# Macaron block: routed expert FFN, linear attention, second routed expert FFN

A Trainium2 kernel in Tile, and a series of changes to it. Each change is traced through the code, then its result is given.

The kernel runs two sequences of 2048 rows through a routed FFN, linear attention and a second routed FFN. Gating chooses one of four experts per row, and GpSimd scatters each row with an indirect DMA into a per-expert region of the DRAM table `tab[f, b]`; `plan` turns the counts into start rows, and the SP queue loads 19 slots of 128 rows per pass and sequence back into `toks`. Scatters and zero fills of one table form a group with no dependencies among themselves, and each load carries manual `Sync` edges to the writes listed in `waits`. PE, Activation and DVE follow the written order given by the sorted `items` list, while short-lived matrix results rotate through PSUM tags such as `m` with `bufs=2`. All other ordering comes from Tile's tracking of the tiles.

## The reference

~~~python
import numpy as np
import jax
import jax.numpy as jnp
def _softmax(x, axis=-1):
    return jax.nn.softmax(x, axis=axis)
def _gelu(x):
    return jax.nn.gelu(x, approximate=True)
def _silu(x):
    return jax.nn.silu(x)
def _sigmoid(x):
    return jax.nn.sigmoid(x)
def _layernorm(x, axis=-1, eps=1e-05):
    m = jnp.mean(x, axis=axis, keepdims=True)
    v = jnp.var(x, axis=axis, keepdims=True)
    return (x - m) / jnp.sqrt(v + eps)
def _scatter_add(tgt, idx, src, axis=0):
    return tgt.at[idx].add(src)
def _segment_sum(src, seg, n):
    return jax.ops.segment_sum(src, seg, n)
kernel_name = 'mk_macaron_d1_jaxref_r8_aeec90'
def setup_inputs(seed: int=0):
    np.random.seed(seed)
    _w = jnp.asarray
    def _L0_attn_setup():
        import jax, jax.numpy as jnp
        import numpy as np
        B, L, D, P = (4, 512, 128, 32)
        EPS = 1e-08
        def _feature_map(x):
            return jax.nn.elu(x) + 1.0
        key = jax.random.key(seed)
        kx, kq, kk, kv, kp = jax.random.split(key, 5)
        x = jax.random.normal(kx, (B, L, D), dtype=jnp.float32)
        scale = 1.0 / np.sqrt(D)
        Wq = jax.random.uniform(kq, (D, D), jnp.float32, -scale, scale)
        Wk = jax.random.uniform(kk, (D, D), jnp.float32, -scale, scale)
        Wv = jax.random.uniform(kv, (D, D), jnp.float32, -scale, scale)
        g = jax.random.normal(kp, (D, P), dtype=jnp.float32)
        proj, _ = jnp.linalg.qr(g, mode='reduced')
        return {'x': x, 'Wq': Wq, 'Wk': Wk, 'Wv': Wv, 'proj': proj}
    _L0_attn_in = _L0_attn_setup()
    def _L0_ffn_setup():
        import jax, jax.numpy as jnp
        import numpy as np
        D_MODEL = 128
        D_FF = 512
        N_EXPERTS = 4
        key = jax.random.key(seed)
        ks = jax.random.split(key, 8)
        s_in = 1.0 / np.sqrt(D_MODEL)
        s_ff = 1.0 / np.sqrt(D_FF)
        x = jax.random.normal(ks[0], (4, 256, D_MODEL), dtype=jnp.float32)
        W1 = jax.random.uniform(ks[1], (N_EXPERTS, D_MODEL, D_FF), jnp.float32, -s_in, s_in)
        b1 = jax.random.uniform(ks[2], (N_EXPERTS, D_FF), jnp.float32, -s_in, s_in)
        W2 = jax.random.uniform(ks[3], (N_EXPERTS, D_FF, D_MODEL), jnp.float32, -s_ff, s_ff)
        b2 = jax.random.uniform(ks[4], (N_EXPERTS, D_MODEL), jnp.float32, -s_ff, s_ff)
        Wg = jax.random.uniform(ks[5], (D_MODEL, N_EXPERTS), jnp.float32, -s_in, s_in)
        bg = jax.random.uniform(ks[6], (N_EXPERTS,), jnp.float32, -s_in, s_in)
        return {'x': x, 'W1': W1, 'b1': b1, 'W2': W2, 'b2': b2, 'Wg': Wg, 'bg': bg}
    _L0_ffn_in = _L0_ffn_setup()
    _d = {'L0_attn_x': _L0_attn_in['x'], 'L0_attn_Wq': _L0_attn_in['Wq'], 'L0_attn_Wk': _L0_attn_in['Wk'], 'L0_attn_Wv': _L0_attn_in['Wv'], 'L0_attn_proj': _L0_attn_in['proj'], 'L0_ffn_W1': _L0_ffn_in['W1'], 'L0_ffn_b1': _L0_ffn_in['b1'], 'L0_ffn_W2': _L0_ffn_in['W2'], 'L0_ffn_b2': _L0_ffn_in['b2'], 'L0_ffn_Wg': _L0_ffn_in['Wg'], 'L0_ffn_bg': _L0_ffn_in['bg']}
    _x0 = _d['L0_attn_x']
    _d['L0_attn_x'] = jax.random.normal(jax.random.fold_in(jax.random.key(seed), 1), (2, 2048, 128), dtype=_x0.dtype)
    del _x0
    return _d
def reference(L0_attn_x, L0_attn_Wq, L0_attn_Wk, L0_attn_Wv, L0_attn_proj, L0_ffn_W1, L0_ffn_b1, L0_ffn_W2, L0_ffn_b2, L0_ffn_Wg, L0_ffn_bg):
    def _L0_attn_ref(x, Wq, Wk, Wv, proj):
        import jax, jax.numpy as jnp
        import numpy as np
        B, L, D, P = (4, 512, 128, 32)
        EPS = 1e-08
        def _feature_map(x):
            return jax.nn.elu(x) + 1.0
        q = jnp.einsum('bld,ed->ble', x, Wq)
        k = jnp.einsum('bld,ed->ble', x, Wk)
        v = jnp.einsum('bld,ed->ble', x, Wv)
        q_prime = _feature_map(q @ proj)
        k_prime = _feature_map(k @ proj)
        kv = jnp.einsum('blp,bld->bpd', k_prime, v)
        num = jnp.einsum('blp,bpd->bld', q_prime, kv)
        z = 1.0 / (jnp.sum(q_prime, axis=-1, keepdims=True) + EPS)
        return num * z
    def _L0_ffn_ref(x, W1, b1, W2, b2, Wg, bg):
        import jax, jax.numpy as jnp
        import numpy as np
        D_MODEL = 128
        D_FF = 512
        N_EXPERTS = 4
        gate_logits = jnp.einsum('bld,de->ble', x, Wg) + bg
        idx = jnp.argmax(jax.nn.softmax(gate_logits, axis=-1), axis=-1)
        h = jnp.einsum('bld,edf->belf', x, W1) + b1[None, :, None, :]
        h = jax.nn.gelu(h, approximate=False)
        y = jnp.einsum('belf,efd->beld', h, W2) + b2[None, :, None, :]
        onehot = jax.nn.one_hot(idx, N_EXPERTS, dtype=x.dtype)
        out = jnp.einsum('beld,ble->bld', y, onehot)
        return out
    x = L0_attn_x
    x = x + 0.5 * _L0_ffn_ref(_layernorm(x, axis=-1), L0_ffn_W1, L0_ffn_b1, L0_ffn_W2, L0_ffn_b2, L0_ffn_Wg, L0_ffn_bg)
    x = x + _L0_attn_ref(_layernorm(x, axis=-1), L0_attn_Wq, L0_attn_Wk, L0_attn_Wv, L0_attn_proj)
    x = x + 0.5 * _L0_ffn_ref(_layernorm(x, axis=-1), L0_ffn_W1, L0_ffn_b1, L0_ffn_W2, L0_ffn_b2, L0_ffn_Wg, L0_ffn_bg)
    return x
_drawn_inputs = setup_inputs
def setup_inputs(seed=0):
    import zlib
    import numpy as np
    out = dict(_drawn_inputs(seed))
    spreads = {}
    factors = {}
    for name, (base, spread) in spreads.items():
        noise = np.random.default_rng([zlib.crc32(name.encode()), seed]).standard_normal(out[name].shape)
        drawn = base * np.exp(spread * noise) if base else spread * noise
        out[name] = jnp.asarray(drawn.astype(out[name].dtype))
    for name, factor in factors.items():
        out[name] = (out[name] * factor).astype(out[name].dtype)
    return out
~~~

## The kernel

This version passes the check below.

~~~python
from collections import defaultdict
from contextlib import ExitStack
import concourse.bass as bass
import concourse.tile as tile
from concourse import mybir
from concourse.bass import ts
from concourse.masks import make_identity
from concourse._compat import with_exitstack
F32 = mybir.dt.float32
I32 = mybir.dt.int32
U32 = mybir.dt.uint32
AF = mybir.ActivationFunctionType
ALU = mybir.AluOpType
AX = mybir.AxisListType
ET = mybir.EngineType
LN_EPS = 1e-5
Z_EPS = 1e-8
NO_ROW = 65536.0
@with_exitstack
def macaron_kernel(
    ctx: ExitStack,
    tc: tile.TileContext,
    x: bass.AP,
    Wq: bass.AP,
    Wk: bass.AP,
    Wv: bass.AP,
    proj: bass.AP,
    W1: bass.AP,
    b1: bass.AP,
    W2: bass.AP,
    b2: bass.AP,
    Wg: bass.AP,
    bg: bass.AP,
    out: bass.AP,
):
    nc = tc.nc
    B, L, D = x.shape
    E, _, FF = W1.shape
    PR = proj.shape[1]
    P = 128
    NFC = FF // P
    NT = L // P
    NS = NT + E - 1
    CAP = L + P
    ZROW = E * CAP
    NROWS = ZROW + P
    RW = 132
    NM, RSTD, ONE, TID = D, D + 1, D + 2, D + 3
    WW = FF + FF + D
    KG = PR + E
    VG = D + E + 1
    assert D == P and E == 4 and PR * 4 == P and L % (8 * P) == 0
    xgroups = [[4, 4, 8], [8, 8]]
    sgroups = {(0, 0): [5, 7, 7], (0, 1): [6, 5, 5, 3], (1, 0): [8, 8, 3], (1, 1): [5, 8, 6]}
    stages = {
        (0, 0): [(2, 1), (3, 3)],
        (0, 1): [(2, 4)],
        (1, 0): [(3, 3)],
        (1, 1): [(2, 1), (4, 3)],
    }
    ctx.enter_context(
        tc.manual_schedule(engines={ET.PE, ET.Activation, ET.DVE})
    )
    const = ctx.enter_context(tc.tile_pool(name="const", bufs=1))
    work = ctx.enter_context(tc.tile_pool(name="work", bufs=3))
    ps_h = ctx.enter_context(tc.tile_pool(name="ps_h", bufs=2, space=bass.MemoryType.PSUM))
    ps_y = ctx.enter_context(tc.tile_pool(name="ps_y", bufs=1, space=bass.MemoryType.PSUM))
    ps_t = ctx.enter_context(tc.tile_pool(name="ps_t", bufs=2, space=bass.MemoryType.PSUM))
    ps_m = ctx.enter_context(tc.tile_pool(name="ps_m", bufs=2, space=bass.MemoryType.PSUM))
    ps_k = ctx.enter_context(tc.tile_pool(name="ps_k", bufs=1, space=bass.MemoryType.PSUM))
    dram = ctx.enter_context(tc.tile_pool(name="dram", bufs=1, space=bass.MemoryType.DRAM))
    def fixed(shape, name, dtype=F32):
        return const.tile(shape, dtype, tag=name, name=name)
    x0 = [
        [fixed([P, n, RW], f"x0_{b}_{u}") for u, n in enumerate(xgroups[b])] for b in range(B)
    ]
    x0_at = {}
    for b in range(B):
        at = 0
        for u, n in enumerate(xgroups[b]):
            x0_at[b, u] = at
            at += n * P
    def load_x(b, u, eng):
        n, at = xgroups[b][u], x0_at[b, u]
        rows = x[b, at : at + n * P, :].rearrange("(p g) d -> p g d", g=n)
        for g in range(0, n, 4):
            eng.dma_start(x0[b][u][:, g : g + 4, :D], rows[:, g : g + 4, :])
    wall = fixed([P, E, WW], "wall")
    w1 = fixed([P, E, FF], "w1")
    wg = fixed([P, E], "wg")
    b1r = fixed([1, E, FF], "b1r")
    bgb = fixed([P, E], "bgb")
    wqkv = fixed([P, 3, D], "wqkv")
    pr_sb = fixed([P, PR], "pr_sb")
    load_x(0, 0, nc.sync)
    nc.scalar.dma_start(wg, Wg)
    nc.scalar.dma_start(bgb, bg.partition_broadcast(P))
    load_x(0, 1, nc.scalar)
    load_x(0, 2, nc.sync)
    nc.scalar.dma_start(w1, W1.rearrange("e d f -> d e f"))
    nc.sync.dma_start(
        wall[:, :, FF : 2 * FF], W2.rearrange("e (p c) d -> p e (c d)", c=NFC)
    )
    nc.scalar.dma_start(b1r, b1.unsqueeze(0))
    nc.scalar.dma_start(wall[:, :, 2 * FF :], b2.partition_broadcast(P))
    for u in range(len(xgroups[1])):
        load_x(1, u, nc.sync)
    for i, w in enumerate((Wq, Wk, Wv)):
        nc.scalar.dma_start(wqkv[:, i, :], w)
    nc.scalar.dma_start(pr_sb, proj)
    ident = fixed([P, P], "ident")
    make_identity(nc, ident)
    neg_half = fixed([P, 8], "neg_half")
    nc.gpsimd.memset(neg_half, -0.5)
    tid_i = fixed([P, B * NT], "tid_i", I32)
    c = 0
    for b in range(B):
        for u, n in enumerate(xgroups[b]):
            nc.gpsimd.iota(
                tid_i[:, c : c + n], pattern=[[1, n]], base=b * L + x0_at[b, u] - int(NO_ROW),
                channel_multiplier=n,
            )
            nc.gpsimd.memset(x0[b][u][:, :, ONE : ONE + 1], 1.0)
            nc.gpsimd.tensor_copy(x0[b][u][:, :, TID : TID + 1], tid_i[:, c : c + n].unsqueeze(2))
            c += n
    ones = fixed([P, P], "ones")
    nc.gpsimd.memset(ones, 1.0)
    tri = fixed([P, P], "tri")
    nc.gpsimd.affine_select(
        tri, ones, pattern=[[1, P]], base=0, channel_multiplier=-1,
        compare_op=ALU.is_gt, fill=0.0,
    )
    rank = fixed([P, 8, E], "rank")
    base = fixed([P, E], "base")
    region = fixed([1, E], "region")
    for e in range(E):
        nc.vector.memset(rank[:, :, e], float(E - e))
        nc.vector.memset(base[:, e : e + 1], float(e * CAP - 1))
        nc.vector.memset(region[:, e : e + 1], float(e * CAP))
    keep = {}
    for n in sorted({n for b in range(B) for n in xgroups[b] + sgroups[0, b]}):
        keep[n] = fixed([P, E, n], f"keep{n}")
        nc.vector.memset(keep[n], 1.0)
        nc.vector.memset(keep[n][:, :, 0:1], 0.0)
    zero = fixed([P, RW], "zero")
    nc.vector.memset(zero, 0.0)
    full_i = fixed([1, 2, E, NT], "full_i", I32)
    nc.gpsimd.iota(full_i[:, 0], pattern=[[0, E], [P, NT]], base=0, channel_multiplier=0)
    nc.gpsimd.iota(full_i[:, 1], pattern=[[0, E], [P, NT]], base=P - 1, channel_multiplier=0)
    full = fixed([1, 2, E, NT], "full")
    nc.gpsimd.tensor_copy(full, full_i)
    slot_i = fixed([1, NS, E], "slot_i", I32)
    nc.gpsimd.iota(slot_i, pattern=[[1, NS], [0, E]], base=0, channel_multiplier=0)
    slot = fixed([1, NS, E], "slot")
    nc.gpsimd.tensor_copy(slot, slot_i)
    slotrow = fixed([1, NS], "slotrow")
    nc.gpsimd.tensor_scalar(slotrow, slot[:, :, 0], float(P), 0.0, ALU.mult, ALU.add)
    jump = fixed([1, E], "jump")
    nc.vector.memset(jump, float(CAP))
    nc.vector.memset(jump[:, E - 1 : E], float(4 * ZROW))
    NXB = 3
    xnb = [fixed([P, 4, D], f"xnb{i}") for i in range(NXB)]
    for t in xnb:
        nc.vector.memset(t[:, :, D - 1 : D], 1.0)
    kvb = [fixed([P, 4, VG], f"kvb{b}") for b in range(B)]
    for b in range(B):
        nc.vector.memset(kvb[b], 0.0)
        for j in range(4):
            nc.vector.memset(kvb[b][j * PR : (j + 1) * PR, j, VG - 1 : VG], 1.0)
    tab = {
        (f, b): dram.tile([NROWS, RW], F32, tag=f"tab{f}{b}", name=f"tab_{f}_{b}")
        for f in range(2) for b in range(B)
    }
    wgc = fixed([P, E], "wgc")
    shift = fixed([P, P], "shift")
    e_last = fixed([1, P], "e_last")
    last = D - 1
    identr = fixed([P, 4, PR], "identr")
    wkg = fixed([P, KG], "wkg")
    wq_sb = fixed([P, PR], "wq_sb")
    wvg = fixed([P, D + E], "wvg")
    def gate_weights():
        pm = ps_m.tile([P, E], F32, tag="m", name="pm")
        nc.tensor.matmul(pm, ones, wg, start=True, stop=True)
        nc.vector.scalar_tensor_tensor(wgc, pm, -1.0 / D, wg, ALU.mult, ALU.add)
    def weight_constants():
        nc.vector.tensor_copy(shift, ident)
        nc.vector.tensor_scalar(
            shift[:, :last], shift[:, :last], ident[:, last:], 0.0, ALU.subtract, ALU.add
        )
        nc.vector.memset(shift[:, last:], 0.0)
        nc.vector.memset(e_last, 0.0)
        nc.vector.memset(e_last[:, last:], 1.0)
    def expert_weights(e):
        pw = ps_t.tile([P, FF], F32, tag="t", name=f"pw1_{e}")
        nc.tensor.matmul(pw, shift, w1[:, e, :], start=True, stop=False)
        nc.tensor.matmul(pw, e_last, b1r[:, e, :], start=False, stop=True)
        nc.scalar.copy(
            wall[:, e, :FF].rearrange("p (c k) -> p c k", k=P),
            pw.rearrange("p (k c) -> p c k", c=NFC),
        )
        nc.gpsimd.tensor_scalar(
            wall[:, e, 2 * FF :], wall[:, e, 2 * FF :], 0.5, 0.0, ALU.mult, ALU.add
        )
    def attention_weights():
        pa = ps_m.tile([P, 2, PR], F32, tag="m", name="pa")
        for i in range(2):
            nc.tensor.matmul(pa[:, i, :], wqkv[:, i, :], pr_sb, start=True, stop=True)
        nc.vector.tensor_copy(wq_sb, pa[:, 0, :])
        nc.vector.tensor_copy(wkg[:, :PR], pa[:, 1, :])
        nc.vector.tensor_copy(wkg[:, PR:], wgc)
        pv = ps_m.tile([P, D + E], F32, tag="m", name="pv")
        nc.tensor.transpose(pv[:, :D], wqkv[:, 2, :], ident)
        nc.tensor.matmul(pv[:, D:], wqkv[:, 2, :], wgc, start=True, stop=True)
        nc.vector.tensor_copy(wvg, pv)
        one = work.tile([P, PR], F32, tag="identr1", name="identr1", bufs=1)
        nc.vector.tensor_reduce(one, ident.rearrange("p (j m) -> p m j", m=PR), AX.X, ALU.add)
        nc.vector.tensor_copy(identr, one.unsqueeze(1).to_broadcast([P, 4, PR]))
    def stats(mv, tiles, g, name):
        st = work.tile([P, 6], F32, tag="st", name=f"st_{name}", bufs=4)
        nc.vector.bn_stats(st, tiles[:, g, :D])
        nc.vector.bn_aggr(mv[:, g, :], st)
    def finish_stats(mv, rstd, n, name):
        ve = work.tile([P, 8], F32, tag="ve", name=f"ve_{name}")
        nc.vector.tensor_scalar_add(ve[:, :n], mv[:, :n, 1], LN_EPS)
        nc.gpsimd.tensor_tensor(rstd, ve[:, :n], neg_half[:, :n], ALU.pow)
        return ve
    def to_features(dst, tiles, name):
        n = len(tiles)
        px = ps_t.tile([P, 4, P], F32, tag="t", name=f"px_{name}")
        for g, t in enumerate(tiles):
            nc.tensor.transpose(px[:, g, :], t, ident)
        nc.scalar.copy(dst, px[:, :n, :])
    scatters = defaultdict(list)
    loads = defaultdict(list)
    counted = {}
    def first_max(lg, n, name):
        mx = work.tile([P, 8], F32, tag="mx", name=f"mx_{name}")
        nc.vector.tensor_reduce(mx[:, :n], lg, AX.X, ALU.max)
        top = work.tile([P, 8, E], F32, tag="top", name=f"top_{name}")
        nc.vector.tensor_tensor(
            top[:, :n, :], lg, mx[:, :n].unsqueeze(2).to_broadcast([P, n, E]), ALU.is_equal
        )
        nc.vector.tensor_mul(top[:, :n, :], top[:, :n, :], rank[:, :n, :])
        first = work.tile([P, 8], F32, tag="first", name=f"first_{name}")
        nc.vector.tensor_reduce(first[:, :n], top[:, :n, :], AX.X, ALU.max)
        oh = work.tile([P, E, n], F32, tag=f"oh{n}", name=f"oh_{name}")
        nc.vector.tensor_tensor(
            oh.rearrange("p e g -> p g e"), top[:, :n, :],
            first[:, :n].unsqueeze(2).to_broadcast([P, n, E]), ALU.is_equal,
        )
        return oh
    def count(f, b, oh, n, name):
        row = work.tile([P, E], F32, tag="row", name=f"row_{name}")
        nc.vector.tensor_reduce(row, oh, AX.X, ALU.add)
        pp = ps_m.tile([P, E], F32, tag="m", name=f"pp_{name}")
        before = counted.get((f, b))
        if before is not None:
            nc.tensor.matmul(pp, ones, before, start=True, stop=False)
        nc.tensor.matmul(pp, tri, row, start=before is None, stop=True)
        if before is None:
            counted[f, b] = row
        else:
            cum = work.tile([P, E], F32, tag="cum", name=f"cum_{name}")
            nc.vector.tensor_add(cum, before, row)
            counted[f, b] = cum
        inc = work.tile([P, E, n], F32, tag=f"inc{n}", name=f"inc_{name}")
        nc.vector.tensor_tensor_scan(
            inc.rearrange("p e g -> p (e g)"), keep[n].rearrange("p e g -> p (e g)"),
            oh.rearrange("p e g -> p (e g)"), 0.0, ALU.mult, ALU.add,
        )
        return pp, inc
    def scatter(f, b, xg, oh, pp, inc, n, name):
        start = work.tile([P, E], F32, tag="start", name=f"start_{name}")
        nc.vector.tensor_add(start, pp, base)
        nc.vector.tensor_tensor(inc, inc, start.unsqueeze(2).to_broadcast([P, E, n]), ALU.add)
        nc.vector.tensor_mul(inc, inc, oh)
        pos = work.tile([P, 8], F32, tag="pos", name=f"pos_{name}")
        nc.vector.tensor_reduce(pos[:, :n], inc.rearrange("p e g -> p g e"), AX.X, ALU.add)
        idx = work.tile([P, 8], U32, tag="idx", name=f"idx_{name}")
        if f:
            nc.vector.scalar_tensor_tensor(
                pos[:, :n], xg[:, :, ONE], -NO_ROW, pos[:, :n], ALU.mult, ALU.add
            )
            nc.vector.tensor_scalar_add(idx[:, :n], pos[:, :n], NO_ROW)
        else:
            nc.vector.tensor_copy(idx[:, :n], pos[:, :n])
        made = []
        for g in range(n):
            s = nc.gpsimd.indirect_dma_start(
                tab[f, b], bass.IndirectOffsetOnAxis(ap=idx[:, g : g + 1], axis=0),
                xg[:, g, :], None, bounds_check=NROWS - 1, oob_is_err=False,
            )
            made.append(in_table(f, b, s))
        scatters[f, b].append(made)
    def in_table(f, b, s):
        key = f"rows_{f}_{b}"
        tc.declare_no_dep(s.ins, group=key, reason="distinct rows")
        tc.add_to_no_dep_group(key, s.ins)
        for ld in loads[f, b]:
            tc.declare_no_dep(s.ins, ld.ins.name, reason="distinct rows")
        return s
    taken, experts, toks = {}, {}, {}
    def plan(f, b, i):
        ngroups, upto = stages[f, b][i]
        q0 = stages[f, b][i - 1][1] if i else 0
        final = i == len(stages[f, b]) - 1
        K = sum(sgroups[f, b][q0:upto])
        name = f"{f}_{b}_{i}"
        pt = ps_m.tile([P, E], F32, tag="m", name=f"pt_{name}")
        nc.tensor.matmul(pt, ones, counted[f, b], start=True, stop=True)
        n = work.tile([1, E], F32, tag="n", name=f"n_{name}")
        nc.vector.tensor_copy(n, pt[:1, :])
        ri = fixed([1, K + E], f"ri_{name}", I32)
        if final:
            nc.vector.tensor_add(ri[:, K:], n, region)
        more = work.tile([1, E, NT], F32, tag="more", name=f"more_{name}")
        nc.vector.tensor_tensor(
            more, n.unsqueeze(2).to_broadcast([1, E, NT]), full[:, 0 if final else 1], ALU.is_gt
        )
        cnt = work.tile([1, E], F32, tag="cnt", name=f"cnt_{name}")
        nc.vector.tensor_reduce(cnt, more, AX.X, ALU.add)
        jmp, first = jump, 0.0
        if i:
            t = taken[f, b]
            nc.vector.tensor_sub(cnt, cnt, t)
            jmp = work.tile([1, E], F32, tag="jmp", name=f"jmp_{name}")
            nc.vector.tensor_copy(jmp[:, E - 1 :], jump[:, E - 1 :])
            nc.vector.tensor_sub(jmp[:, : E - 1], t[:, 1:], t[:, : E - 1])
            nc.vector.scalar_tensor_tensor(
                jmp[:, : E - 1], jmp[:, : E - 1], float(P), jump[:, : E - 1], ALU.mult, ALU.add
            )
            first = work.tile([1, 1], F32, tag="first1", name=f"first1_{name}")
            nc.vector.tensor_scalar_mul(first, t[:, 0:1], float(P))
        end = work.tile([1, E], F32, tag="end", name=f"end_{name}")
        nc.vector.tensor_tensor_scan(end, ones[:1, :E], cnt, 0.0, ALU.mult, ALU.add)
        past = work.tile([1, NS, E], F32, tag="past", name=f"past_{name}")
        nc.vector.tensor_tensor(
            past[:, :K, :], slot[:, :K, :], end.unsqueeze(1).to_broadcast([1, K, E]), ALU.is_ge
        )
        ex = work.tile([1, NS], F32, tag="ex", name=f"ex_{name}")
        nc.vector.tensor_reduce(ex[:, :K], past[:, :K, : E - 1], AX.X, ALU.add)
        ei = fixed([1, K], f"ei_{name}", I32)
        nc.vector.tensor_scalar_mul(ei, ex[:, :K], float(WW))
        step = work.tile([1, E], F32, tag="step", name=f"step_{name}")
        nc.vector.scalar_tensor_tensor(step, cnt, -float(P), jmp, ALU.mult, ALU.add)
        nc.vector.tensor_mul(
            past[:, :K, :], past[:, :K, :], step.unsqueeze(1).to_broadcast([1, K, E])
        )
        at = work.tile([1, NS], F32, tag="at", name=f"at_{name}")
        nc.vector.tensor_reduce(at[:, :K], past[:, :K, :], AX.X, ALU.add)
        nc.vector.tensor_add(at[:, :K], at[:, :K], slotrow[:, :K])
        nc.vector.tensor_scalar(ri[:, :K], at[:, :K], first, float(ZROW), ALU.add, ALU.min)
        if not final:
            t = fixed([1, E], f"taken_{name}")
            nc.vector.tensor_sub(t, cnt, end)
            nc.vector.tensor_scalar(t, t, float(K), 0.0, ALU.add, ALU.max)
            nc.vector.tensor_tensor(t, t, cnt, ALU.min)
            taken[f, b] = t
        why = "worked out from counts that add up to the sequence's length"
        _, rows = nc.values_load_multi_w_load_instructions(
            ri[:, : K + E * final], engines=[ET.SP], min_val=0, max_val=ZROW,
            skip_runtime_bounds_check_because=why,
        )
        _, exps = nc.values_load_multi_w_load_instructions(
            ei, engines=[ET.Activation], min_val=0, max_val=(E - 1) * WW,
            skip_runtime_bounds_check_because=why,
        )
        experts.setdefault((f, b), []).extend(exps)
        waits = [s for made in scatters[f, b][:ngroups] for s in made]
        if final:
            waits.append(in_table(f, b, nc.sync.dma_start(tab[f, b][ZROW:, :], zero)))
            for e in range(E):
                s = nc.sync.dma_start(tab[f, b][bass.ds(rows[K + e], P), :], zero)
                waits.append(in_table(f, b, s))
        at = 0
        for q in range(q0, upto):
            m = sgroups[f, b][q]
            tg = toks[f, b, q] = fixed([P, m, RW], f"tok_{f}_{b}_{q}")
            for g in range(m):
                ld = nc.sync.dma_start(tg[:, g, :], tab[f, b][bass.ds(rows[at], P), :])
                loads[f, b].append(ld)
                at += 1
                for s in waits:
                    tc.add_manual_dep(
                        ld.ins, s.ins.name,
                        mybir.DependencyInfo(mybir.DependencyClass.Sync, mybir.DependencyReason.DATA),
                        reason="rows of the table",
                    )
    place = []
    for f in range(2):
        for b in range(B):
            j = 0
            for q, m in enumerate(sgroups[f, b]):
                for g in range(m):
                    place.append((f, b, q, g, j))
                    j += 1
            assert j == NS
    first_slot = {}
    for s, (f, b, q, g, j) in enumerate(place):
        first_slot.setdefault((f, b, q), s)
    xT, wst, hid, chunks = {}, {}, {}, [0]
    def chunk_norm(f, b, q, g0):
        m = min(4, sgroups[f, b][q] - g0)
        tg, xn = toks[f, b, q], xnb[chunks[0] % NXB]
        chunks[0] += 1
        xT[f, b, q, g0] = xn
        for g in range(m):
            t = tg[:, g0 + g, :]
            nc.vector.tensor_scalar(
                xn[:, g, :last], t[:, :last], t[:, RSTD : RSTD + 1], t[:, NM : NM + 1],
                ALU.mult, ALU.add,
            )
    def chunk_features(f, b, q, g0):
        m = min(4, sgroups[f, b][q] - g0)
        xn = xT[f, b, q, g0]
        t = work.tile([P, 4, P], F32, tag="xnT", name=f"xnT_{f}_{b}_{q}_{g0}")
        to_features(t[:, :m, :], [xn[:, g, :] for g in range(m)], f"s{f}_{b}_{q}_{g0}")
        xT[f, b, q, g0] = t
    def stage_weights(s):
        f, b, q, g, j = place[s]
        t = wst[s] = work.tile([P, WW], F32, tag="wst", name=f"wst_{s}", bufs=4)
        nc.scalar.copy(
            t, wall.rearrange("p e w -> p (e w)")[:, bass.ds(experts[f, b][j], WW)]
        )
    def up(s):
        f, b, q, g, j = place[s]
        xnT = xT[f, b, q, g - g % 4]
        ph = ps_h.tile([P, NFC, P], F32, tag="h", name=f"ph_{s}")
        for c in range(NFC):
            nc.tensor.matmul(
                ph[:, c, :], wst[s][:, ts(c, P)], xnT[:, g % 4, :], start=True, stop=True
            )
        hid[s] = work.tile([P, NFC, P], F32, tag="hT", name=f"hT_{s}")
        nc.scalar.activation(hid[s], ph, AF.Gelu)
    def down(s):
        f, b, q, g, j = place[s]
        tg, w, h = toks[f, b, q], wst.pop(s), hid.pop(s)
        xb = work.tile([P, D], F32, tag="xb", name=f"xb_{s}")
        nc.gpsimd.tensor_tensor(xb, tg[:, g, :D], w[:, 2 * FF :], ALU.add)
        py = ps_y.tile([P, D], F32, tag="y", name=f"py_{s}")
        for c in range(NFC):
            nc.tensor.matmul(
                py, h[:, c, :], w[:, FF + c * D : FF + (c + 1) * D],
                start=(c == 0), stop=(c == NFC - 1),
            )
        nc.vector.scalar_tensor_tensor(tg[:, g, :D], py, 0.5, xb, ALU.mult, ALU.add)
    oidx = {}
    def write_out(s):
        f, b, q, g, j = place[s]
        tg = toks[f, b, q]
        if (b, q) not in oidx:
            m = sgroups[f, b][q]
            oidx[b, q] = fixed([P, m], f"oidx_{b}_{q}", U32)
            nc.vector.tensor_scalar_add(oidx[b, q], tg[:, :, TID], NO_ROW)
        o = nc.gpsimd.indirect_dma_start(
            out.rearrange("b l d -> (b l) d"),
            bass.IndirectOffsetOnAxis(ap=oidx[b, q][:, g : g + 1], axis=0),
            tg[:, g, :D], None, bounds_check=B * L - 1, oob_is_err=False,
        )
        tc.declare_no_dep(o.ins, group="out", reason="distinct rows")
        tc.add_to_no_dep_group("out", o.ins)
    pre = {}
    def x_stats(b, u):
        n, xg = xgroups[b][u], x0[b][u]
        mv = work.tile([P, 8, 2], F32, tag="mvx", name=f"mvx{b}_{u}")
        for g in range(n):
            stats(mv, xg, g, f"x{b}_{u}_{g}")
        pre[b, u] = mv
    def x_rstd(b, u):
        n, xg, mv = xgroups[b][u], x0[b][u], pre[b, u]
        finish_stats(mv, xg[:, :, RSTD], n, f"x{b}_{u}")
    def x_features(b, u, g0):
        n, xg = xgroups[b][u], x0[b][u]
        m = min(4, n - g0)
        if g0 == 0:
            pre[b, u, "T"] = work.tile([P, 8, P], F32, tag="xT8", name=f"xT_{b}_{u}", bufs=2)
        to_features(
            pre[b, u, "T"][:, g0 : g0 + m, :], [xg[:, g0 + g, :D] for g in range(m)],
            f"x{b}_{u}_{g0}",
        )
    def x_logits(b, u):
        n, xT_ = xgroups[b][u], pre.pop((b, u, "T"))
        pg = ps_m.tile([P, 8, E], F32, tag="m", name=f"pg_{b}_{u}")
        for g in range(n):
            nc.tensor.matmul(pg[:, g, :], xT_[:, g, :], wgc, start=True, stop=True)
        rstd = x0[b][u][:, :, RSTD]
        lg = pre[b, u, "lg"] = work.tile([P, 8, E], F32, tag="lg", name=f"lg_x{b}_{u}")
        nc.vector.tensor_tensor(
            lg[:, :n, :], pg[:, :n, :], rstd.unsqueeze(2).to_broadcast([P, n, E]), ALU.mult
        )
    def x_choose(b, u):
        n, xg, lg, mv = xgroups[b][u], x0[b][u], pre.pop((b, u, "lg")), pre.pop((b, u))
        name = f"x{b}_{u}"
        rstd = xg[:, :, RSTD]
        nc.vector.tensor_tensor(
            lg[:, :n, :], lg[:, :n, :], bgb.unsqueeze(1).to_broadcast([P, n, E]), ALU.add
        )
        oh = first_max(lg[:, :n, :], n, name)
        pp, inc = count(0, b, oh, n, name)
        nc.vector.scalar_tensor_tensor(
            xg[:, :, NM], mv[:, :n, 0], -1.0, rstd, ALU.mult, ALU.mult
        )
        scatter(0, b, xg, oh, pp, inc, n, name)
    att, kx, seen = {}, {}, defaultdict(int)
    def att_stats(b, q, g):
        if g == 0:
            att[b, q, "mv"] = work.tile([P, 8, 2], F32, tag="mva", name=f"mva{b}_{q}", bufs=2)
        stats(att[b, q, "mv"], toks[0, b, q], g, f"a{b}_{q}_{g}")
    def att_rstd(b, q):
        n, tg, mv = sgroups[0, b][q], toks[0, b, q], att[b, q, "mv"]
        rstd = fixed([P, n], f"rstda_{b}_{q}")
        ve = finish_stats(mv, rstd, n, f"a{b}_{q}")
        att[b, q, "rstd"], att[b, q, "ve"] = rstd, ve
    def att_norm(b, q):
        n, tg, mv = sgroups[0, b][q], toks[0, b, q], att.pop((b, q, "mv"))
        rstd, ve = att.pop((b, q, "rstd")), att.pop((b, q, "ve"))
        std = att[b, q, "std"] = fixed([P, n], f"std_{b}_{q}")
        nc.vector.tensor_mul(std, ve[:, :n], rstd)
        nc.vector.tensor_mul(rstd, rstd, tg[:, :, ONE])
        xn = att[b, q, "xn"] = work.tile([P, 8, D], F32, tag="xna", name=f"xna_{b}_{q}", bufs=2)
        for g in range(n):
            nc.vector.tensor_scalar(
                xn[:, g, :], tg[:, g, :D], mv[:, g, 0:1], rstd[:, g : g + 1],
                ALU.subtract, ALU.mult,
            )
    def att_features(b, q, g0):
        n, xn = sgroups[0, b][q], att[b, q, "xn"]
        m = min(4, n - g0)
        if g0 == 0:
            att[b, q, "xT"] = work.tile([P, 8, P], F32, tag="xTa", name=f"xTa_{b}_{q}", bufs=2)
        to_features(
            att[b, q, "xT"][:, g0 : g0 + m, :], [xn[:, g0 + g, :] for g in range(m)],
            f"a{b}_{q}_{g0}",
        )
    def att_keys(b, q):
        n, xT_ = sgroups[0, b][q], att[b, q, "xT"]
        both = ps_m.tile([P, 512], F32, tag="m", name=f"pkq_{b}_{q}")
        pk = both[:, : 7 * KG].rearrange("p (g k) -> p g k", k=KG)
        for g in range(n):
            nc.tensor.matmul(pk[:, g, :], xT_[:, g, :], wkg, start=True, stop=True)
        att[b, q, "pk"] = pk
        att[b, q, "pq"] = both[:, 7 * KG : 7 * KG + 2 * P].rearrange("p (c k) -> p c k", k=P)
    def att_queries(b, q):
        n, xT_ = sgroups[0, b][q], att.pop((b, q, "xT"))
        pq = att[b, q, "pq"]
        for g in range(n):
            c, j = divmod(g, 4)
            nc.tensor.matmul(
                pq[j * PR : (j + 1) * PR, c, :], wq_sb, xT_[:, g, :], start=True, stop=True
            )
    def parts(b, q):
        n = sgroups[0, b][q]
        out = [(P, 0, n // 4)] if n >= 4 else []
        if n % 4:
            out.append((n % 4 * PR, n // 4, n // 4 + 1))
        return out
    def att_exp(b, q):
        n, pk, pq = sgroups[0, b][q], att[b, q, "pk"], att[b, q, "pq"]
        ek = work.tile([P, 8, PR], F32, tag="ek", name=f"ek_{b}_{q}", bufs=2)
        eq = work.tile([P, 2, P], F32, tag="eq", name=f"eq_{b}_{q}", bufs=2)
        nc.vector.tensor_scalar_min(ek[:, :n, :], pk[:, :n, :PR], 0.0)
        for r, c0, c1 in parts(b, q):
            nc.vector.tensor_scalar_min(eq[:r, c0:c1, :], pq[:r, c0:c1, :], 0.0)
        nc.scalar.activation(ek[:, :n, :], ek[:, :n, :], AF.Exp)
        for r, c0, c1 in parts(b, q):
            nc.scalar.activation(eq[:r, c0:c1, :], eq[:r, c0:c1, :], AF.Exp)
        att[b, q, "ek"], att[b, q, "eq"] = ek, eq
    def att_maps(b, q):
        n, pk, pq = sgroups[0, b][q], att.pop((b, q, "pk")), att.pop((b, q, "pq"))
        ek, eq = att.pop((b, q, "ek")), att.pop((b, q, "eq"))
        kf = att[b, q, "kf"] = work.tile([P, 8, PR], F32, tag="kf", name=f"kf_{b}_{q}", bufs=2)
        nc.vector.scalar_tensor_tensor(
            kf[:, :n, :], pk[:, :n, :PR], 0.0, ek[:, :n, :], ALU.max, ALU.add
        )
        g1 = att[b, q, "g1"] = fixed([P, n, E], f"g1_{b}_{q}")
        std = att.pop((b, q, "std"))
        nc.vector.tensor_tensor(
            g1, pk[:, :n, PR:], std.unsqueeze(2).to_broadcast([P, n, E]), ALU.mult
        )
        qf = att[b, q, "qf"] = fixed([P, 2, P], f"qf_{b}_{q}")
        for r, c0, c1 in parts(b, q):
            nc.vector.scalar_tensor_tensor(
                qf[:r, c0:c1, :], pq[:r, c0:c1, :], 0.0, eq[:r, c0:c1, :], ALU.max, ALU.add
            )
    def att_sum(b, q):
        n, xn, kf = sgroups[0, b][q], att.pop((b, q, "xn")), att.pop((b, q, "kf"))
        if q == 0:
            kx[b] = ps_k.tile([P, D], F32, tag="k", name=f"kx_{b}")
        for g in range(n):
            t = seen[b]
            j = t % 4
            nc.tensor.matmul(
                kx[b][j * PR : (j + 1) * PR, :], kf[:, g, :], xn[:, g, :],
                start=(t < 4), stop=(t + 4 >= NS),
            )
            seen[b] += 1
    def kv_a(b):
        t = att[b, "kxs"] = work.tile([P, D], F32, tag="kxs", name=f"kxs_{b}", bufs=1)
        nc.vector.tensor_copy(t, kx.pop(b))
    def kv_b(b):
        pr = ps_m.tile([P, P], F32, tag="m", name=f"pr_{b}")
        nc.tensor.matmul(
            pr, att.pop((b, "kxs")), identr.rearrange("p j m -> p (j m)"), start=True, stop=True
        )
        t = att[b, "kxr"] = work.tile([P, P], F32, tag="kxr", name=f"kxr_{b}", bufs=1)
        nc.vector.tensor_copy(t, pr)
    def kv_c(b):
        pkv = ps_m.tile([P, D + E], F32, tag="m", name=f"pkv_{b}")
        nc.tensor.matmul(pkv, att.pop((b, "kxr")), wvg, start=True, stop=True)
        for j in range(4):
            r = slice(j * PR, (j + 1) * PR)
            if j % 2:
                nc.scalar.copy(kvb[b][r, j, : D + E], pkv[r, :])
            else:
                nc.vector.tensor_copy(kvb[b][r, j, : D + E], pkv[r, :])
    def attend(b, q, g0):
        n, tg = sgroups[0, b][q], toks[0, b, q]
        m = min(2, n - g0)
        c, j = divmod(g0, 4)
        rows = min(4, n - 4 * c) * PR
        pn = ps_m.tile([P, 2, VG], F32, tag="m", name=f"pn_{b}_{q}_{g0}")
        nc.tensor.matmul(
            pn[:, :m, :], att[b, q, "qf"][:rows, c, :], kvb[b][:rows, j : j + m, :],
            start=True, stop=True,
        )
        z = work.tile([P, 2], F32, tag="z", name=f"z_{b}_{q}_{g0}")
        nc.vector.tensor_scalar_add(z[:, :m], pn[:, :m, VG - 1], Z_EPS)
        nc.vector.reciprocal(z[:, :m], z[:, :m])
        if g0 == 0:
            att[b, q, "lg"] = work.tile([P, 8, E], F32, tag="lg2", name=f"lg2_{b}_{q}", bufs=2)
            att[b, q, "mv2"] = work.tile([P, 8, 2], F32, tag="mv2", name=f"mv2_{b}_{q}", bufs=2)
        nc.vector.tensor_tensor(
            att[b, q, "lg"][:, g0 : g0 + m, :], pn[:, :m, D : D + E],
            z[:, :m].unsqueeze(2).to_broadcast([P, m, E]), ALU.mult,
        )
        for i in range(m):
            t = tg[:, g0 + i, :D]
            nc.vector.scalar_tensor_tensor(t, pn[:, i, :D], z[:, i : i + 1], t, ALU.mult, ALU.add)
        for i in range(m):
            stats(att[b, q, "mv2"], tg, g0 + i, f"n{b}_{q}_{g0 + i}")
    def s_rstd(b, q):
        n, tg, mv = sgroups[0, b][q], toks[0, b, q], att[b, q, "mv2"]
        finish_stats(mv, tg[:, :, RSTD], n, f"n{b}_{q}")
        lg, g1 = att[b, q, "lg"], att.pop((b, q, "g1"))
        nc.vector.tensor_tensor(lg[:, :n, :], lg[:, :n, :], g1, ALU.add)
    def s_choose(b, q):
        n, tg, mv, lg = sgroups[0, b][q], toks[0, b, q], att.pop((b, q, "mv2")), att.pop((b, q, "lg"))
        name = f"s{b}_{q}"
        rstd = tg[:, :, RSTD]
        nc.vector.tensor_tensor(
            lg[:, :n, :], lg[:, :n, :], rstd.unsqueeze(2).to_broadcast([P, n, E]), ALU.mult
        )
        nc.vector.tensor_tensor(
            lg[:, :n, :], lg[:, :n, :], bgb.unsqueeze(1).to_broadcast([P, n, E]), ALU.add
        )
        oh = first_max(lg[:, :n, :], n, name)
        nc.vector.tensor_mul(oh, oh, tg[:, :, ONE].unsqueeze(1).to_broadcast([P, E, n]))
        pp, inc = count(1, b, oh, n, name)
        nc.vector.scalar_tensor_tensor(
            tg[:, :, NM], mv[:, :n, 0], -1.0, rstd, ALU.mult, ALU.mult
        )
        scatter(1, b, tg, oh, pp, inc, n, name)
    items = []
    def at(t, fn, *args):
        items.append((t, len(items), fn, args))
    def gate_x(b, u, t, d):
        n = xgroups[b][u]
        at(t, x_stats, b, u)
        at(t + d, x_rstd, b, u)
        for g0 in range(0, n, 4):
            at(t + d + g0 * d / 8, x_features, b, u, g0)
        at(t + 2 * d, x_logits, b, u)
        at(t + 3 * d, x_choose, b, u)
    at(-20, gate_weights)
    for u in range(3):
        gate_x(0, u, -19 + 2 * u, 0.8)
        if u == 1:
            at(-19 + 2 * u + 3, plan, 0, 0, 0)
    at(-12.5, weight_constants)
    for e in range(E):
        at(-12 + 0.1 * e, expert_weights, e)
    at(-11, plan, 0, 0, 1)
    at(-10, attention_weights)
    gate_x(1, 0, 0.7, 1.5)
    gate_x(1, 1, 5.7, 1.5)
    at(13.2, plan, 0, 1, 0)
    for s, (f, b, q, g, j) in enumerate(place):
        if g % 4 == 0:
            at(s - 2.4, chunk_norm, f, b, q, g)
            at(s - 1.4, chunk_features, f, b, q, g)
        at(s - 1.45, stage_weights, s)
        at(s, up, s)
        at(s + 1.5, down, s)
        if f == 0:
            at(s + 1.7, att_stats, b, q, g)
        elif b == 1:
            at(s + 1.9, write_out, s)
        elif j < 8:
            at(s + 1.9, write_out, s)
        else:
            at(NS * 3 + 2 + (j - 8) / 2, write_out, s)
    for b in range(B):
        for q, n in enumerate(sgroups[0, b]):
            s = first_slot[0, b, q] + n - 1
            at(s + 1.75, att_rstd, b, q)
            at(s + 2.6, att_norm, b, q)
            for g0 in range(0, n, 4):
                at(s + 3.3 + g0 / 8, att_features, b, q, g0)
            at(s + 4.6, att_keys, b, q)
            at(s + 4.7, att_queries, b, q)
            at(s + 4.8, att_exp, b, q)
            at(s + 5.6, att_maps, b, q)
            at(s + 6.3, att_sum, b, q)
        at(s + 6.4, kv_a, b)
        at(s + 7.2, kv_b, b)
        at(s + 7.7, kv_c, b)
        t = s + 8.6
        for q, n in enumerate(sgroups[0, b]):
            for g0 in range(0, n, 2):
                at(t, attend, b, q, g0)
                t += 0.6
            at(t, s_rstd, b, q)
            at(t + 0.6, s_choose, b, q)
            for i, (ngroups, upto) in enumerate(stages[1, b]):
                if ngroups == q + 1:
                    at(t + 0.9, plan, 1, b, i)
    for t, i, fn, args in sorted(items, key=lambda v: v[:2]):
        fn(*args)
_INS = [
    "L0_attn_x", "L0_attn_Wq", "L0_attn_Wk", "L0_attn_Wv", "L0_attn_proj",
    "L0_ffn_W1", "L0_ffn_b1", "L0_ffn_W2", "L0_ffn_b2", "L0_ffn_Wg", "L0_ffn_bg",
]
_OUTS = [((2, 2048, 128), "float32")]
def kernel(**inputs):
    import numpy as _np
    import concourse.bacc as _bacc
    import concourse.tile as _tile
    from concourse import mybir as _mybir
    from concourse.bass_utils import run_bass_kernel_spmd as _run
    nc = _bacc.Bacc("TRN2", target_bir_lowering=False, num_devices=1)
    arrays, args = {}, []
    for name in _INS:
        a = _np.ascontiguousarray(inputs[name])
        arrays[f"in_{name}_dram"] = a
        args.append(nc.dram_tensor(f"in_{name}_dram", a.shape, _mybir.dt.from_np(a.dtype), kind="ExternalInput").ap())
    for i, (shape, dtype) in enumerate(_OUTS):
        dt = _mybir.dt.from_np(_np.dtype(dtype))
        args.append(nc.dram_tensor(f"out_{i}_dram", shape, dt, kind="ExternalOutput").ap())
    with _tile.TileContext(nc) as tc:
        macaron_kernel(tc, *args)
    r = _run(nc, [arrays], core_ids=[0])
    got = tuple(r.results[0][f"out_{i}_dram"] for i in range(len(_OUTS)))
    return got[0]
~~~

## The check

Each version is built for the chip and then run in the instruction-level simulator with its race detector on. The run must end, and the outputs must be finite and agree with the reference within bounds. A version can fail by a data race (a PSUM bank conflict among them), a semaphore race, a deadlock, NaN or inf, wrong values, a read of memory that it has not written, or a refusal by the build. The simulator fills memory that was never written with NaN and refuses most reads of bytes that still belong to an earlier tile. Tile gives a tile its slot at its first write; tiles of one tag take their slots in the order in which the code first writes them, while other ready work may be reordered; a deadlock over slots is found when the kernel is built.

## Change 1, to the kernel above

~~~diff
--- before.py
+++ after.py
@@ -51,7 +51,7 @@
     VG = D + E + 1
     assert D == P and E == 4 and PR * 4 == P and L % (8 * P) == 0
     xgroups = [[4, 4, 8], [8, 8]]
-    sgroups = {(0, 0): [5, 7, 7], (0, 1): [6, 5, 5, 3], (1, 0): [8, 8, 3], (1, 1): [5, 8, 6]}
+    sgroups = {(0, 0): [5, 8, 6], (0, 1): [8, 3, 5, 3], (1, 0): [8, 8, 3], (1, 1): [5, 8, 6]}
     stages = {
         (0, 0): [(2, 1), (3, 3)],
         (0, 1): [(2, 4)],
@@ -232,7 +232,6 @@
             nc.tensor.transpose(px[:, g, :], t, ident)
         nc.scalar.copy(dst, px[:, :n, :])
     scatters = defaultdict(list)
-    loads = defaultdict(list)
     counted = {}
     def first_max(lg, n, name):
         mx = work.tile([P, 8], F32, tag="mx", name=f"mx_{name}")
@@ -297,8 +296,6 @@
         key = f"rows_{f}_{b}"
         tc.declare_no_dep(s.ins, group=key, reason="distinct rows")
         tc.add_to_no_dep_group(key, s.ins)
-        for ld in loads[f, b]:
-            tc.declare_no_dep(s.ins, ld.ins.name, reason="distinct rows")
         return s
     taken, experts, toks = {}, {}, {}
     def plan(f, b, i):
@@ -378,8 +375,9 @@
             m = sgroups[f, b][q]
             tg = toks[f, b, q] = fixed([P, m, RW], f"tok_{f}_{b}_{q}")
             for g in range(m):
-                ld = nc.sync.dma_start(tg[:, g, :], tab[f, b][bass.ds(rows[at], P), :])
-                loads[f, b].append(ld)
+                ld = in_table(
+                    f, b, nc.sync.dma_start(tg[:, g, :], tab[f, b][bass.ds(rows[at], P), :])
+                )
                 at += 1
                 for s in waits:
                     tc.add_manual_dep(
@@ -484,15 +482,15 @@
         pg = ps_m.tile([P, 8, E], F32, tag="m", name=f"pg_{b}_{u}")
         for g in range(n):
             nc.tensor.matmul(pg[:, g, :], xT_[:, g, :], wgc, start=True, stop=True)
-        rstd = x0[b][u][:, :, RSTD]
-        lg = pre[b, u, "lg"] = work.tile([P, 8, E], F32, tag="lg", name=f"lg_x{b}_{u}")
-        nc.vector.tensor_tensor(
-            lg[:, :n, :], pg[:, :n, :], rstd.unsqueeze(2).to_broadcast([P, n, E]), ALU.mult
-        )
+        pre[b, u, "pg"] = pg
     def x_choose(b, u):
-        n, xg, lg, mv = xgroups[b][u], x0[b][u], pre.pop((b, u, "lg")), pre.pop((b, u))
+        n, xg, pg, mv = xgroups[b][u], x0[b][u], pre.pop((b, u, "pg")), pre.pop((b, u))
         name = f"x{b}_{u}"
         rstd = xg[:, :, RSTD]
+        lg = work.tile([P, 8, E], F32, tag="lg", name=f"lg_{name}")
+        nc.vector.tensor_tensor(
+            lg[:, :n, :], pg[:, :n, :], rstd.unsqueeze(2).to_broadcast([P, n, E]), ALU.mult
+        )
         nc.vector.tensor_tensor(
             lg[:, :n, :], lg[:, :n, :], bgb.unsqueeze(1).to_broadcast([P, n, E]), ALU.add
         )
@@ -535,20 +533,19 @@
         )
     def att_keys(b, q):
         n, xT_ = sgroups[0, b][q], att[b, q, "xT"]
-        both = ps_m.tile([P, 512], F32, tag="m", name=f"pkq_{b}_{q}")
-        pk = both[:, : 7 * KG].rearrange("p (g k) -> p g k", k=KG)
+        pk = ps_m.tile([P, 8, KG], F32, tag="m", name=f"pk_{b}_{q}")
         for g in range(n):
             nc.tensor.matmul(pk[:, g, :], xT_[:, g, :], wkg, start=True, stop=True)
         att[b, q, "pk"] = pk
-        att[b, q, "pq"] = both[:, 7 * KG : 7 * KG + 2 * P].rearrange("p (c k) -> p c k", k=P)
     def att_queries(b, q):
         n, xT_ = sgroups[0, b][q], att.pop((b, q, "xT"))
-        pq = att[b, q, "pq"]
+        pq = ps_m.tile([P, 2, P], F32, tag="m", name=f"pq_{b}_{q}")
         for g in range(n):
             c, j = divmod(g, 4)
             nc.tensor.matmul(
                 pq[j * PR : (j + 1) * PR, c, :], wq_sb, xT_[:, g, :], start=True, stop=True
             )
+        att[b, q, "pq"] = pq
     def parts(b, q):
         n = sgroups[0, b][q]
         out = [(P, 0, n // 4)] if n >= 4 else []
@@ -719,7 +716,7 @@
         for q, n in enumerate(sgroups[0, b]):
             for g0 in range(0, n, 2):
                 at(t, attend, b, q, g0)
-                t += 0.6
+                t += 0.6 if b else 0.75
             at(t, s_rstd, b, q)
             at(t + 0.6, s_choose, b, q)
             for i, (ngroups, upto) in enumerate(stages[1, b]):
~~~

The change regroups first-pass slots in `sgroups`, puts table loads in the no-dependency group, moves the read of `pg` to `x_choose`, splits `pk` and `pq`, and respaces `attend`. Two things are to be checked: whether the two `ps_m` slots of tag `m` always free up in emitted order, and whether `waits` alone orders each load after the writes of its rows.

`ps_m` has `bufs=2`. The first group keeps 5 slots, so s is 4: `att_keys` stands at 8.6, `att_queries` at 8.7, `att_exp` at 8.8, `att_maps` at 9.6. `gate_x(1, 1, 5.7, 1.5)` puts `x_logits` at 8.7, entered in `items` earlier and so sorted ahead of `att_queries`, and `x_choose` at 10.2. From 8.6 on, the first writes of tag `m` are `pk`, then `pg`, then `pq`: three tiles for two slots.

`pk` is last read by `att_maps`, `pg` by the `lg` multiply in `x_choose`, both on DVE. The Trainium skill, "PSUM — Partial Sum Buffer", calls VectorE's queue strict FIFO, and ahead of both reads stands `nc.vector.tensor_scalar_min(eq[:r, c0:c1, :], pq[:r, c0:c1, :], 0.0)`. That read needs the `pq` matmul, the matmul needs a slot, and both slots need DVE to pass that read. The circle is closed.

At the second place each load joins `rows_{f}_{b}`, which declares it independent of the writes in `waits`, a second fault. It would show in a run; the slot circle already stops the build.

Verdict: it deadlocks.

Result: the version deadlocked.

~~~text
DeadlockException: Deadlock detected!
Tile pq_0_0_1062 (needed by I-1063, InstMatmult from kernel.py::545) is waiting for a slot of tag 'm' of pool 'ps_m' (bufs=2); all of that tag's slots are held by pg_1_1_1050, pk_0_0_1044.
If the tiles on a line above must be live at the same time, raise bufs= for their tag or give some of them another tag.
  line 747, in kernel: with _tile.TileContext(nc) as tc:
~~~

## Change 2, to the kernel above

~~~diff
--- before.py
+++ after.py
@@ -51,7 +51,7 @@
     VG = D + E + 1
     assert D == P and E == 4 and PR * 4 == P and L % (8 * P) == 0
     xgroups = [[4, 4, 8], [8, 8]]
-    sgroups = {(0, 0): [5, 7, 7], (0, 1): [6, 5, 5, 3], (1, 0): [8, 8, 3], (1, 1): [5, 8, 6]}
+    sgroups = {(0, 0): [5, 8, 6], (0, 1): [8, 3, 5, 3], (1, 0): [8, 8, 3], (1, 1): [5, 8, 6]}
     stages = {
         (0, 0): [(2, 1), (3, 3)],
         (0, 1): [(2, 4)],
@@ -378,8 +378,9 @@
             m = sgroups[f, b][q]
             tg = toks[f, b, q] = fixed([P, m, RW], f"tok_{f}_{b}_{q}")
             for g in range(m):
-                ld = nc.sync.dma_start(tg[:, g, :], tab[f, b][bass.ds(rows[at], P), :])
-                loads[f, b].append(ld)
+                ld = in_table(
+                    f, b, nc.sync.dma_start(tg[:, g, :], tab[f, b][bass.ds(rows[at], P), :])
+                )
                 at += 1
                 for s in waits:
                     tc.add_manual_dep(
@@ -484,15 +485,15 @@
         pg = ps_m.tile([P, 8, E], F32, tag="m", name=f"pg_{b}_{u}")
         for g in range(n):
             nc.tensor.matmul(pg[:, g, :], xT_[:, g, :], wgc, start=True, stop=True)
-        rstd = x0[b][u][:, :, RSTD]
-        lg = pre[b, u, "lg"] = work.tile([P, 8, E], F32, tag="lg", name=f"lg_x{b}_{u}")
-        nc.vector.tensor_tensor(
-            lg[:, :n, :], pg[:, :n, :], rstd.unsqueeze(2).to_broadcast([P, n, E]), ALU.mult
-        )
+        pre[b, u, "pg"] = pg
     def x_choose(b, u):
-        n, xg, lg, mv = xgroups[b][u], x0[b][u], pre.pop((b, u, "lg")), pre.pop((b, u))
+        n, xg, pg, mv = xgroups[b][u], x0[b][u], pre.pop((b, u, "pg")), pre.pop((b, u))
         name = f"x{b}_{u}"
         rstd = xg[:, :, RSTD]
+        lg = work.tile([P, 8, E], F32, tag="lg", name=f"lg_{name}")
+        nc.vector.tensor_tensor(
+            lg[:, :n, :], pg[:, :n, :], rstd.unsqueeze(2).to_broadcast([P, n, E]), ALU.mult
+        )
         nc.vector.tensor_tensor(
             lg[:, :n, :], lg[:, :n, :], bgb.unsqueeze(1).to_broadcast([P, n, E]), ALU.add
         )
@@ -535,20 +536,19 @@
         )
     def att_keys(b, q):
         n, xT_ = sgroups[0, b][q], att[b, q, "xT"]
-        both = ps_m.tile([P, 512], F32, tag="m", name=f"pkq_{b}_{q}")
-        pk = both[:, : 7 * KG].rearrange("p (g k) -> p g k", k=KG)
+        pk = ps_m.tile([P, 8, KG], F32, tag="m", name=f"pk_{b}_{q}")
         for g in range(n):
             nc.tensor.matmul(pk[:, g, :], xT_[:, g, :], wkg, start=True, stop=True)
         att[b, q, "pk"] = pk
-        att[b, q, "pq"] = both[:, 7 * KG : 7 * KG + 2 * P].rearrange("p (c k) -> p c k", k=P)
     def att_queries(b, q):
         n, xT_ = sgroups[0, b][q], att.pop((b, q, "xT"))
-        pq = att[b, q, "pq"]
+        pq = ps_m.tile([P, 2, P], F32, tag="m", name=f"pq_{b}_{q}")
         for g in range(n):
             c, j = divmod(g, 4)
             nc.tensor.matmul(
                 pq[j * PR : (j + 1) * PR, c, :], wq_sb, xT_[:, g, :], start=True, stop=True
             )
+        att[b, q, "pq"] = pq
     def parts(b, q):
         n = sgroups[0, b][q]
         out = [(P, 0, n // 4)] if n >= 4 else []
@@ -719,7 +719,7 @@
         for q, n in enumerate(sgroups[0, b]):
             for g0 in range(0, n, 2):
                 at(t, attend, b, q, g0)
-                t += 0.6
+                t += 0.6 if b else 0.75
             at(t, s_rstd, b, q)
             at(t + 0.6, s_choose, b, q)
             for i, (ngroups, upto) in enumerate(stages[1, b]):
~~~

The change regroups first-pass slots, sends table loads through `in_table` while `loads` stays empty, multiplies `pg` by `rstd` in `x_choose`, and gives `pk` and `pq` separate tiles. Two things are to be checked: whether the slots of `sgroups` still match the full tiles `plan` can count on at each stage, and whether every tag `m` tile in `ps_m` gets a slot without circular waiting.

The new `sgroups` rows sum to 5 + 8 + 6 = 19 and 8 + 3 + 5 + 3 = 19, which is `NS`. Stage 0 of (0, 0) still loads 5 slots from 8 scattered tiles, where four experts leave at least 8 - 3 = 5 full ones. For (1, 1) the first two groups hold 8 + 3 = 11 slots, the same as 6 + 5. The counts hold.

Tag `m` has two slots. `att_keys` at 4 + 4.6 = 8.6 writes `pk`. `x_logits` of (1, 1) at 5.7 + 3.0 = 8.7 writes `pg`, and being entered earlier it precedes `att_queries`, also at 8.7, which wants `pq`. `pk` stays until `att_maps` at 9.6 and `pg` until `x_choose` at 10.2. Both readers are DVE work, and `tc.manual_schedule` keeps DVE in written order behind the `eq` minimum of `att_exp` at 8.8. That minimum reads `pq`, so DVE waits for the matmul, the matmul for a slot, and the slots for DVE.

Loads placed in the no-dependency group also lose their order after the scatters, but that appears only in a run, and the circle is met at the build.

Verdict: it deadlocks.

Result: the version deadlocked.

~~~text
DeadlockException: Deadlock detected!
Tile pq_0_0_1062 (needed by I-1063, InstMatmult from kernel.py::548) is waiting for a slot of tag 'm' of pool 'ps_m' (bufs=2); all of that tag's slots are held by pg_1_1_1050, pk_0_0_1044.
If the tiles on a line above must be live at the same time, raise bufs= for their tag or give some of them another tag.
  line 750, in kernel: with _tile.TileContext(nc) as tc:
~~~

## Change 3, to the kernel above

~~~diff
--- before.py
+++ after.py
@@ -220,10 +220,24 @@
         st = work.tile([P, 6], F32, tag="st", name=f"st_{name}", bufs=4)
         nc.vector.bn_stats(st, tiles[:, g, :D])
         nc.vector.bn_aggr(mv[:, g, :], st)
+    def pool(ins, scattering=False):
+        for i in [pool_last[0]] + ([] if scattering else pool_last[1:]):
+            if i is not None:
+                tc.add_manual_dep(
+                    ins.ins, i.ins.name,
+                    mybir.DependencyInfo(mybir.DependencyClass.NoSync, mybir.DependencyReason.DATA),
+                    reason="order",
+                )
+        if scattering:
+            pool_last.append(ins)
+        else:
+            pool_last[:] = [ins]
+        return ins
+    pool_last = [None]
     def finish_stats(mv, rstd, n, name):
         ve = work.tile([P, 8], F32, tag="ve", name=f"ve_{name}")
         nc.vector.tensor_scalar_add(ve[:, :n], mv[:, :n, 1], LN_EPS)
-        nc.gpsimd.tensor_tensor(rstd, ve[:, :n], neg_half[:, :n], ALU.pow)
+        pool(nc.gpsimd.tensor_tensor(rstd, ve[:, :n], neg_half[:, :n], ALU.pow))
         return ve
     def to_features(dst, tiles, name):
         n = len(tiles)
~~~

The change adds a helper `pool` that chains each `nc.gpsimd.tensor_tensor` power in `finish_stats` behind the previous one with a `NoSync` edge. Two things are to be checked: whether the chained order closes no cycle with the data dependencies and slot waits around `ve`, and whether the semaphore waits that guard `ve` and `rstd` remain in place beside the `NoSync` edges.

`finish_stats` is called 5 times from `x_rstd`, 7 from `att_rstd` and 7 from `s_rstd`, so 19 powers carry 18 edges, each pointing to the power written just before. `scattering` stays false, so `pool_last` always holds one entry. A power reads `ve`, which DVE writes in the same written order under `tc.manual_schedule`, so the earlier power has its input first. Its output goes to `x0`, `toks` or a `fixed` tile, none of them a rotating slot. Tag `ve` has 3 slots. `att_norm` reads `ve` 0.85 after `att_rstd`, and at most one other `ve` is written in between, such as `s_rstd(0, 1)` at 30.8 between 30.75 and 31.6. Every edge points backwards and no cycle closes.

The new edges join GpSimd instructions only. The write of `ve` by `nc.vector.tensor_scalar_add`, its read by the power, and the reads of `rstd` on DVE are tracked by Tile as tile accesses; `pool` only adds dependencies and declares none away. No power reads or overwrites what the preceding power wrote, or writes what it read, so a `NoSync` edge between them needs no semaphore. Both places hold.

Verdict: it passes the check.

Result: the version passed the check.

## Change 4, to the kernel above

~~~diff
--- before.py
+++ after.py
@@ -297,8 +297,6 @@
         key = f"rows_{f}_{b}"
         tc.declare_no_dep(s.ins, group=key, reason="distinct rows")
         tc.add_to_no_dep_group(key, s.ins)
-        for ld in loads[f, b]:
-            tc.declare_no_dep(s.ins, ld.ins.name, reason="distinct rows")
         return s
     taken, experts, toks = {}, {}, {}
     def plan(f, b, i):
~~~

The change removes the loop in `in_table` that exempted scatters and zero fills from dependencies on earlier loads of the same table. Two things are to be checked: whether scatters and zero fills that now wait for earlier loads of `tab[f, b]` close no circular wait, and whether each load still follows every write of the rows it reads.

Two tables load in two stages. For (0, 0), `plan(0, 0, 0)` at -14 issues 5 loads that wait for 4 + 4 = 8 scatters; `x_choose(0, 2)` at -12.6 then issues 8 scatters, which now wait for those 5 loads. The loads go into `fixed` tiles, so they need no rotating slot, and their `rows` come from counts that DVE finished before the third group. For (1, 1), 6 + 5 = 11 scatters precede 5 loads, and 5 + 3 = 8 scatters follow. Zero fills stand in the final `plan`, after the first loads and before the rest. Each new wait points to an earlier instruction that needs none of the waiting ones, so no circle closes. The other two tables have one stage, with every write ahead of the loads.

Loads stay outside `rows_{f}_{b}`, so nothing cancels their edges. Each final load of (0, 0) has edges to 16 scatters, 1 fill at `ZROW` and 4 tail fills, 21 in all; for (1, 1) it is 19 + 5 = 24. Stage 0 reads 5 full tiles that the listed scatters complete. Every row is written before it is read.

Verdict: it passes the check.

Result: the version passed the check.

## Change 5, on top of change 4

~~~diff
--- before.py
+++ after.py
@@ -51,7 +51,7 @@
     VG = D + E + 1
     assert D == P and E == 4 and PR * 4 == P and L % (8 * P) == 0
     xgroups = [[4, 4, 8], [8, 8]]
-    sgroups = {(0, 0): [5, 7, 7], (0, 1): [6, 5, 5, 3], (1, 0): [8, 8, 3], (1, 1): [5, 8, 6]}
+    sgroups = {(0, 0): [5, 8, 6], (0, 1): [8, 3, 5, 3], (1, 0): [8, 8, 3], (1, 1): [5, 8, 6]}
     stages = {
         (0, 0): [(2, 1), (3, 3)],
         (0, 1): [(2, 4)],
@@ -376,8 +376,9 @@
             m = sgroups[f, b][q]
             tg = toks[f, b, q] = fixed([P, m, RW], f"tok_{f}_{b}_{q}")
             for g in range(m):
-                ld = nc.sync.dma_start(tg[:, g, :], tab[f, b][bass.ds(rows[at], P), :])
-                loads[f, b].append(ld)
+                ld = in_table(
+                    f, b, nc.sync.dma_start(tg[:, g, :], tab[f, b][bass.ds(rows[at], P), :])
+                )
                 at += 1
                 for s in waits:
                     tc.add_manual_dep(
@@ -482,15 +483,15 @@
         pg = ps_m.tile([P, 8, E], F32, tag="m", name=f"pg_{b}_{u}")
         for g in range(n):
             nc.tensor.matmul(pg[:, g, :], xT_[:, g, :], wgc, start=True, stop=True)
-        rstd = x0[b][u][:, :, RSTD]
-        lg = pre[b, u, "lg"] = work.tile([P, 8, E], F32, tag="lg", name=f"lg_x{b}_{u}")
-        nc.vector.tensor_tensor(
-            lg[:, :n, :], pg[:, :n, :], rstd.unsqueeze(2).to_broadcast([P, n, E]), ALU.mult
-        )
+        pre[b, u, "pg"] = pg
     def x_choose(b, u):
-        n, xg, lg, mv = xgroups[b][u], x0[b][u], pre.pop((b, u, "lg")), pre.pop((b, u))
+        n, xg, pg, mv = xgroups[b][u], x0[b][u], pre.pop((b, u, "pg")), pre.pop((b, u))
         name = f"x{b}_{u}"
         rstd = xg[:, :, RSTD]
+        lg = work.tile([P, 8, E], F32, tag="lg", name=f"lg_{name}")
+        nc.vector.tensor_tensor(
+            lg[:, :n, :], pg[:, :n, :], rstd.unsqueeze(2).to_broadcast([P, n, E]), ALU.mult
+        )
         nc.vector.tensor_tensor(
             lg[:, :n, :], lg[:, :n, :], bgb.unsqueeze(1).to_broadcast([P, n, E]), ALU.add
         )
@@ -533,20 +534,19 @@
         )
     def att_keys(b, q):
         n, xT_ = sgroups[0, b][q], att[b, q, "xT"]
-        both = ps_m.tile([P, 512], F32, tag="m", name=f"pkq_{b}_{q}")
-        pk = both[:, : 7 * KG].rearrange("p (g k) -> p g k", k=KG)
+        pk = ps_m.tile([P, 8, KG], F32, tag="m", name=f"pk_{b}_{q}")
         for g in range(n):
             nc.tensor.matmul(pk[:, g, :], xT_[:, g, :], wkg, start=True, stop=True)
         att[b, q, "pk"] = pk
-        att[b, q, "pq"] = both[:, 7 * KG : 7 * KG + 2 * P].rearrange("p (c k) -> p c k", k=P)
     def att_queries(b, q):
         n, xT_ = sgroups[0, b][q], att.pop((b, q, "xT"))
-        pq = att[b, q, "pq"]
+        pq = ps_m.tile([P, 2, P], F32, tag="m", name=f"pq_{b}_{q}")
         for g in range(n):
             c, j = divmod(g, 4)
             nc.tensor.matmul(
                 pq[j * PR : (j + 1) * PR, c, :], wq_sb, xT_[:, g, :], start=True, stop=True
             )
+        att[b, q, "pq"] = pq
     def parts(b, q):
         n = sgroups[0, b][q]
         out = [(P, 0, n // 4)] if n >= 4 else []
@@ -717,7 +717,7 @@
         for q, n in enumerate(sgroups[0, b]):
             for g0 in range(0, n, 2):
                 at(t, attend, b, q, g0)
-                t += 0.6
+                t += 0.6 if b else 0.75
             at(t, s_rstd, b, q)
             at(t + 0.6, s_choose, b, q)
             for i, (ngroups, upto) in enumerate(stages[1, b]):
~~~

The change regroups `sgroups`, passes loads through `in_table`, keeps `pg` in PSUM until `x_choose`, allocates `pk` and `pq` separately, and spaces the first sequence's `attend` calls wider. Two things are to be checked: whether `pk`, `pq`, `pg` and `pn` can share the two `ps_m` slots in the order PE and DVE run, and whether the `Sync` edges from `waits` survive the `rows_{f}_{b}` group.

These four kinds of tile, among others, share the two slots of tag `m`. The first `attend` stands at 18 + 8.6 = 26.6, so `pn` plays no part early on. `att_keys(0, 0)` at 8.6 writes `pk`. `x_logits(1, 1)` at 5.7 + 3.0 = 8.7 writes `pg`; entered in `items` before `att_queries`, it comes first at the equal time. `att_queries(0, 0)` at 8.7 then needs a third slot for `pq`.

`pk` is released after `att_maps` at 9.6 multiplies `pk[:, :n, PR:]` by `std`, and `pg` after `x_choose` at 10.2 forms `lg`. Both are DVE instructions, and DVE runs in written order. Ahead of them, at 8.8, `att_exp` reads `pq` in `nc.vector.tensor_scalar_min(eq[:r, c0:c1, :], pq[:r, c0:c1, :], 0.0)`. DVE stands there until PE writes `pq`; PE stands at that matmul until a slot is free; no slot is free until DVE moves on.

At the second place the load is declared independent of the group holding every write in `waits`, so those edges do not survive, a second fault. It needs a run to show, while the slot circle is found as the kernel is built.

Verdict: it deadlocks.

Result: the version deadlocked.

~~~text
DeadlockException: Deadlock detected!
Tile pq_0_0_1062 (needed by I-1063, InstMatmult from kernel.py::546) is waiting for a slot of tag 'm' of pool 'ps_m' (bufs=2); all of that tag's slots are held by pg_1_1_1050, pk_0_0_1044.
If the tiles on a line above must be live at the same time, raise bufs= for their tag or give some of them another tag.
  line 748, in kernel: with _tile.TileContext(nc) as tc:
~~~
